# A change to a kernel

A Trainium2 kernel in raw Bass. Each change is traced through the code before it is run; then its result is given, and at the end why.

## The inputs

From the reference program:

~~~python
kernel_name = 'mk_gnn_resnorm_d1_gnn_r32_6c48cc'
~~~

The reference program's inputs, by name, type and shape:

~~~text
x: float32 [3125, 128]
src: int32 [100000]
dst: int32 [100000]
L0_gnn_Wq: float32 [2, 128, 128]
L0_gnn_bq: float32 [2, 128]
L0_gnn_Wk: float32 [2, 128, 128]
L0_gnn_bk: float32 [2, 128]
L0_gnn_Wv: float32 [2, 128, 128]
L0_gnn_bv: float32 [2, 128]
L0_gnn_Wo: float32 [2, 128, 128]
L0_gnn_bo: float32 [2, 128]
L0_gnn_Wpos: float32 [2, 128, 128]
L0_gnn_bpos: float32 [2, 128]
L0_gnn_Wdeg: float32 [2, 1, 128]
L0_gnn_bdeg: float32 [2, 128]
L0_gnn_ln1_g: float32 [2, 128]
L0_gnn_ln1_b: float32 [2, 128]
L0_gnn_ln2_g: float32 [2, 128]
L0_gnn_ln2_b: float32 [2, 128]
L0_gnn_W1: float32 [2, 128, 512]
L0_gnn_b1: float32 [2, 512]
L0_gnn_W2: float32 [2, 512, 128]
L0_gnn_b2: float32 [2, 128]
~~~

## The kernel

This version passes the check below. Parts that the changes do not touch are left out, as marked.

~~~python
import math
import numpy as np
import concourse.bass as bass
from concourse import mybir
from contextlib import ExitStack
F32 = mybir.dt.float32
BF16 = mybir.dt.bfloat16
I32 = mybir.dt.int32
ALU = mybir.AluOpType
ACT = mybir.ActivationFunctionType
AX = mybir.AxisListType
N, E, D, H, L, FF = 3125, 100000, 128, 8, 2, 512
HD = D // H
P = 128
NT = -(-N // P)
NLAST = N - (NT - 1) * P
GC = 8
GE = GC * P
NG = -(-E // GE)
ELAST = E - (NG - 1) * GE
LAST_CHUNKS = -(-ELAST // P)
MW = D + H
SLOTS = 4
# ... lines 24 to 29 stand in the diff
HI = -(-N // (2 * LO)) * 2
EC = NG * GC
ER = E // P
EREST = E - P * ER
HB = 28
NHB = EC // HB
HOTS = 3
# ... lines 37 to 42 left out
FIRST_SLOT, SLOT_END = 24, 48
NSLOT = SLOT_END - FIRST_SLOT
TAIL = 3
PAD = 16
# ... lines 47 to 50 left out
TOFF = 32
FAR = 1 << 20
MAXPAIRS = NG * NT
# ... lines 54 to 60 stand in the diff
        def sb(name, shape, dt=F32):
            return ctx.enter_context(nc.sbuf_tensor(name, shape, dt))
        def sem(name):
            return ctx.enter_context(nc.semaphore(name))
# ... lines 65 to 72 left out
        qkv = sb("qkv", [P, NT, 3 * D])
        q_parts = sb("q_parts", [P, NT, 3 * D], BF16)
        acc = sb("acc", [P, NT, MW])
# ... lines 76 to 102 left out
        wfold = sb("wfold", [P, L, 3 * D])
        degw = sb("degw", [P, L, 3 * D])
        wo = sb("wo", [P, L, D])
        w1g = sb("w1g", [P, L, FF])
# ... lines 107 to 127 left out
        dev = sb("dev", [P, NT])
        dev2 = sb("dev2", [P, NT])
        degn = sb("degn", [P, NT])
# ... lines 131 to 137 stand in the diff
        def row_buf(k, dt=F32):
            return kv_flat[0:NG, k * GE:(k + 1) * GE].bitcast(dt) if dt != F32 else kv_flat[0:NG, k * GE:(k + 1) * GE]
        src_i, dst_i, src_f, dst_f, dst_back = row_buf(0, I32), row_buf(1, I32), row_buf(2), row_buf(6), row_buf(7)
# ... lines 141 to 159 left out
        src_hi = hotT[:, :, :].rearrange("p b e -> p (b e)")[:, 0:2 * EC].rearrange("p (c two) -> p c two", two=2)
        src_ci = prod[:, 0:EC].bitcast(I32)
        zT_all = acc[:, :, 0:D]
# ... lines 163 to 169 stand in the diff
        hid = [hid_slot[:, :]] + [kv_flat[:, u * FF:(u + 1) * FF] for u in range(1, TAIL)]
        ps = ctx.enter_context(nc.psum_tensor("ps", [P, 8, 512], F32))
        qd = ps[:, 0:2, :].rearrange("p b n -> p (b n)")
        agg = ps[:, 2, 0:MW]
        lanes = ps[:, 3, 0:P]
        shares = ps[:, 7, 0:GC * H].rearrange("p (c h) -> p c h", h=H)
        cnt = ps[:, 4, 0:2 * HI]
        tp_first = [ps[:, 5 + u, 0:P] for u in range(2)]
# ... lines 178 to 185 stand in the diff
        q_first = [ps[:, t // 4 % 4, t % 4 * D:(t % 4 + 1) * D] for t in range(NT)]
        kv_tab = [nc.dram_tensor(f"kv_tab{l}", [NT * P, 2 * D], F32) for l in range(L)]
# ... lines 188 to 204 left out
        rows_in = [sems(f"rows_in{l}_", ROWS) for l in range(L)]
# ... lines 206 to 256 left out
        evac_done = sems("evac_done")
        rs_done = sems("rs_done")
        ag_done = sems("ag_done")
# ... lines 260 to 269 left out
        z1T_done = sems("z1T_done")
# ... lines 271 to 273 left out
        x3_sum = sems("x3_sum")
        x3_first = sem("x3_first")
        x3_stats = sems("x3_stats")
        x3_moments = sems("x3_moments")
# ... lines 278 to 281 left out
        z2T_done = sem("z2T_done")
        next_ps = sem("next_ps")
# ... lines 284 to 290 left out
        def pair_words(eng, base):
            read = {}
            def word(d):
                if d not in read:
                    w = eng.value_load(pair_tab[0:1, bass.ds(base + d + 2, 1)], min_val=0, max_val=MAXPAIRS * WORD + WORD - 1)
                    least = 0 if isinstance(base, int) and base + d < 0 else 1
                    read[d] = (eng.snap((w >> WORD_BITS).with_bounds(min_val=least, max_val=MAXPAIRS)),
                               eng.snap((w & (WORD - 1)).with_bounds(min_val=1, max_val=MAXPAIRS + TOFF)))
                return read[d]
            return word
        def tile_of(eng, pr, shift):
            return eng.snap((pr + TOFF - shift).with_bounds(min_val=0, max_val=NT - 1))
# ... lines 303 to 308 stand in the diff
        def tail_start(eng):
            t = eng.value_load(slot_tab[0:1, NSLOT:NSLOT + 1], min_val=0, max_val=NT - TAIL)
            return eng.snap(t.with_bounds(min_val=0, max_val=NT - TAIL))
# ... lines 312 to 322 left out
        def at(t):
            return bass.ds(t, 1)
        @block.sync
        def _(sp):
            sp.dma_start(src_ci[:, 0:ER], src_d[0:P * ER].rearrange("(p c) -> p c", c=ER)).then_inc(src_in, 16)
            sp.wait_ge(pad_clear, 1)
            sp.dma_start(src_ci[0:EREST, ER:ER + 1], src_d[P * ER:E].rearrange("(p c) -> p c", c=1)).then_inc(src_in, 16)
# ... lines 330 to 355 left out
            for a, b in zip(TAB_PIECES, TAB_PIECES[1:]):
                sp.wait_ge(kv_done, b)
                sp.dma_start(table[:, a:b, :], qkv[:, a:b, D:3 * D]).then_inc(tab_out, 16)
            sp.wait_ge(tab_ready, 1)
            for l in range(L):
                def store(t, s, rows=P):
                    if l < L - 1:
                        to = kv_tab[l + 1][t * P:(t + 1) * P, :] if isinstance(t, int) else kv_tab[l + 1][bass.ds(t * P, P), :]
                        sp.dma_start(to, qkv[:, at(t), D:3 * D].rearrange("p o d -> p (o d)")).then_inc(row_out[l], 16)
                    else:
                        to = out_d[t * P:t * P + rows, :] if isinstance(t, int) else out_d[bass.ds(t * P, P), :]
                        sp.dma_start(to, z2[s][0:rows, :]).then_inc(row_out[l], 16)
# ... lines 368 to 372 left out
                for g in range(NG):
                    r = g % ROWS
                    if g >= ROWS:
                        sp.wait_ge(exp_done[l], max(1, g - ROWS))
                    elif l:
# ... lines 378 to 390 stand in the diff
                start = tail_start(sp)
                with sp.If(start < NT - TAIL):
                    with sp.Fori(start, NT - TAIL) as t:
# ... lines 394 to 450 left out
        def _(act):
            links = [0]
            def link(ins):
                links[0] += 1
                ins.then_inc(act_chain, 1)
                act.wait_ge(act_chain, links[0])
# ... lines 457 to 459 left out
            def normalise(t):
                after(act, tp_done, t - UN + 1)
                nc.scalar.activation(z[:, t % UN, :], x[:, t, :], ACT.Identity,
                                     bias=nmr[:, at(t)], scale=rstd[:, at(t)]).then_inc(z_done, 1)
# ... lines 464 to 474 left out
            nc.scalar.activation(dst_col[:, :, :].rearrange("p (b c) g -> p b (c g)", b=2), ps[:, 2:4, 0:4 * NG], ACT.Copy).then_inc(cols_read, 1)
            stats_sd()
            def fold(l):
                act.wait_ge(f_posT_ps, l + 1)
                nc.scalar.activation(posT, ps[:, 5, 0:P], ACT.Copy).then_inc(f_posT, 1)
# ... lines 480 to 482 left out
                nc.scalar.activation(wd_bc, ones[:, :], ACT.Copy, scale=vecs[:, l, 6:7]).then_inc(f_cols, 1)
                act.wait_ge(f_w_ps, l + 1)
                nc.scalar.activation(w_scaled, ps[:, 6, 0:3 * D], ACT.Copy, scale=vecs[:, l, 0:1]).then_inc(f_w, 1)
# ... lines 486 to 489 left out
                nc.scalar.activation(w1g[:, l, :], w1, ACT.Copy, scale=vecs[:, l, 2:3]).then_inc(f_done, 1)
            fold(0)
            act.wait_ge(nmr_done, 1)
            for s in range(NT + 1):
                if s < NT:
                    normalise(s)
                if s >= 1:
                    t = s - 1
                    act.wait_ge(tp_done, t + 1)
                    nc.scalar.activation(zT_all[:, t, :], tp_first[t % 2], ACT.Copy).then_inc(zT_done, 1)
            act.wait_ge(sq_sum, 1)
            nc.scalar.activation(dcol[:, 1:2], ps[:, 7, 0:1], ACT.Sqrt, scale=1.0 / (N - 1)).then_inc(deg_sd, 1)
            for l in range(1, L):
                fold(l)
            for l in range(L):
                def copy_agT(n, s, banks):
                    act.wait_ge(agT_ps[l], n + 1)
                    nc.scalar.activation(agT[s], banks["agT"], ACT.Copy).then_inc(agT_done[l], 1)
                def inverse_root(n, s, which, moments, log, scale):
                    act.wait_ge(moments, n + 1)
                    nc.scalar.activation(spot[:, s, which, 8:9], spot[:, s, which, 7:8], ACT.Ln, bias=eps_col[:, :]).then_inc(log, 1)
                    act.wait_ge(log, n + 1)
                    nc.scalar.activation(spot[:, s, which, 9:10], spot[:, s, which, 8:9], ACT.Exp, scale=-0.5).then_inc(scale, 1)
                def scale_x2(n, s):
                    inverse_root(n, s, 0, x2_moments[l], x2_log[l], x2_scale[l])
                def scale_x3(n, s):
# ... lines 516 to 522 stand in the diff
                        last = nc.scalar.activation(hid[s][:, c * P:(c + 1) * P], banks["h"][c], ACT.Gelu, bias=b1f[:, l, c:c + 1])
                    last.then_inc(h_done[l], 1)
# ... lines 525 to 531 stand in the diff
                if l:
                    act.wait_ge(layer_done, l)
                with act.Fori(0, NU) as i:
                    tb = bass.ds(UN * i, UN)
                    if l == 0:
                        act.wait_ge(qkv_done, UN * i + UN)
                    nc.scalar.activation(q_parts[:, tb, 0:D], qkv[:, tb, 0:D], ACT.Copy).then_inc(q_part[0], 1)
                with act.Fori(0, NU) as i:
                    tb = bass.ds(UN * i, UN)
                    act.wait_ge(q_rest, l * NU + i + 1)
                    nc.scalar.activation(q_parts[:, tb, D:2 * D], acc[:, tb, 0:D], ACT.Copy).then_inc(q_part[1], 1)
# ... lines 543 to 546 left out
                def one_hots(word, d, r, n):
                    a = word(d - 1)[0]
                    b, shift = word(d)
                    act.wait_ge(rows_in[l][r], 16 * (n + 1))
                    with act.Fori(a, b) as pr:
                        t = tile_of(act, pr, shift)
                        act.wait_ge(hotT_ready[l], pr + 1)
                        nc.scalar.activation(dist[:, :], dst_rows[:, r, :], ACT.Abs, bias=neg_node[:, at(t)]).then_inc(dist_done[l], 1)
                        act.wait_ge(dist_done[l], pr + 1)
                        act.wait_ge(hotT_used[l], pr + 1)
                        nc.scalar.activation(hotT[:, bass.ds(pr % 2, 1), :], dist[:, :], ACT.Relu, bias=1.0, scale=-1.0).then_inc(hotT_ready[l], 1)
                def weights(u, g):
                    act.wait_ge(att_done[l], g + 1)
                    nc.scalar.activation(msg[:, u % 2, :, D:MW], att[:, :].rearrange("p (c h) -> p c h", h=H), ACT.Exp,
                                         scale=1.0 / SCALE)
                    nc.scalar.activation(shares, att[:, :].rearrange("p (c h) -> p c h", h=H), ACT.Exp,
                                         scale=1.0 / SCALE).then_inc(exp_done[l], 1)
                word = pair_words(act, 0)
                one_hots(word, 0, 0, 0)
                act.wait_ge(self_att, l + 1)
# ... lines 567 to 610 stand in the diff
                        n = early_number(act, t)
                        copy_agT(n, 0, in_slot)
                        scale_x2(n, 0)
                        copy_z1T(n, 0, in_slot)
# ... lines 615 to 633 left out
        def _(dve):
            links = [0]
            def link(ins):
                links[0] += 1
                ins.then_inc(chain, 1)
                dve.wait_ge(chain, links[0])
            def tile_stats(t):
                nc.vector.bn_stats(stats[:, at(t), :], x[:, at(t), :]).then_inc(st_done, 1)
            def variance():
# ... lines 643 to 645 left out
                nc.vector.tensor_tensor(sq_dev[:, :], stats[:, :, 2], stats[:, :, 5], ALU.add).then_inc(mv_done, 1)
# ... lines 647 to 650 left out
                nc.vector.scalar_tensor_tensor(out=var[:, :], in0=sq_dev[:, :], scalar=1.0 / D, in1=gap2[:, :],
                                               op0=ALU.mult, op1=ALU.add).then_inc(mv_done, 1)
            def scales():
# ... lines 654 to 658 left out
                nc.vector.tensor_scalar(nmr[:, :], nmr[:, :], 1.0, None, ALU.add).then_inc(nmr_done, 1)
            nc.vector.memset(src_ci[:, ER:EC], -1).then_inc(pad_clear, 1)
# ... lines 661 to 671 left out
            def hot_block(k):
                dve.wait_ge(hot_used, k + 1)
                for hots, parts, n in ((hot_lo, src_lo, LO), (hot_hi, src_hi, HI)):
                    last = nc.vector.tensor_tensor(hots[k % HOTS].rearrange("p c (n two) -> p c n two", two=2),
                                                   spread(lo_ref[:, 0:n // 2, :], 1, HB),
                                                   spread(parts[:, k * HB:(k + 1) * HB, :], 2, n // 2), ALU.is_equal)
                last.then_inc(hot_ready, 1)
            def tile_counts():
# ... lines 680 to 688 left out
                nc.vector.scalar_tensor_tensor(out=npair[:, :], in0=tiles[:, 1:2], scalar=1.0, in1=tiles[:, 0:1],
                                               op0=ALU.add, op1=ALU.subtract).then_inc(npair_ready, 1)
            def slot_words_out():
                low = ps[0:1, 7, 384:384 + NG]
                a, b = 2 * FIRST_SLOT, 2 * SLOT_END
                numbers = lane_row[0:1, FIRST_SLOT:SLOT_END]
# ... lines 695 to 702 stand in the diff
                    old, new = slot_f[k % 2], slot_f[(k + 1) % 2]
                    link(nc.vector.tensor_tensor(new[:, PAD:PAD + NSLOT], old[:, PAD:PAD + NSLOT],
                                                 old[:, PAD - (1 << k):PAD + NSLOT - (1 << k)], ALU.min))
                link(nc.vector.memset(slot_row[:, 0:1], 0.0))
# ... lines 707 to 713 stand in the diff
            def pair_words_out():
                dve.wait_ge(pair_ps, 1)
                first_ps, count_ps, tile_ps = (ps[0:1, 7, 128 * k:128 * k + NG] for k in (1, 2, 3))
                link(nc.vector.memset(pair_f[:, 2, :], float(TOFF)))
# ... lines 718 to 734 left out
            dve.wait_ge(hot_used, NHB + HOTS)
# ... lines 736 to 745 left out
            nc.vector.tensor_reduce(dcol[:, 0:1], dev2[:, :], AX.X, ALU.add).then_inc(sq_ready, 1)
# ... lines 747 to 750 left out
            for t in range(NT):
                dve.wait_ge(qkv_ps, t + 1)
                nc.vector.scalar_tensor_tensor(out=qkv[:, t, D:3 * D], in0=degw[:, 0, D:3 * D], scalar=degn[:, t:t + 1],
                                               in1=kv_first[t % 4], op0=ALU.mult, op1=ALU.add).then_inc(kv_done, 1)
# ... lines 755 to 763 left out
            for l in range(L):
# ... lines 765 to 799 left out
                def evacuate(end, shift):
                    t = tile_of(dve, end - 1, shift)
                    dve.wait_ge(agg_done[l], end)
                    dve.wait_ge(evac_done[l], end + 1)
                    nc.vector.tensor_tensor(acc[:, at(t), :], acc[:, at(t), :],
                                            agg.unsqueeze(1), ALU.add).then_inc(evac_done[l], 1)
                def one_hot(u, g, t):
                    nc.vector.scalar_tensor_tensor(out=hot[:, u % 2, :, :], in0=dst_col[:, :, at(g)].broadcast_to([P, GC, P]),
                                                   scalar=neg_base[:, at(t)], in1=spread(lanes, 1, GC),
                                                   op0=ALU.add, op1=ALU.is_equal).then_inc(hot_done[l], 1)
# ... lines 810 to 816 left out
                def share_out(t, n, s):
                    nc.vector.reciprocal(rsum[:, s, :], acc[:, at(t), D:MW].rearrange("p o h -> p (o h)")).then_inc(rs_done[l], 1)
                    dve.wait_ge(rs_done[l], n + 1)
                    nc.vector.tensor_tensor(ag[s].rearrange("p (h d) -> p h d", d=HD),
                                            acc[:, at(t), 0:D].rearrange("p o (h d) -> p (o h) d", d=HD),
                                            spread(rsum[:, s, :], 2, HD), ALU.mult).then_inc(ag_done[l], 1)
                def moments(n, s, which, source, summed, stats_done, moments_done):
                    settle(dve)
                    dve.wait_ge(summed, n + 1)
                    nc.vector.bn_stats(spot[:, s, which, 0:6], source).then_inc(stats_done, 1)
                    settle(dve)
                    dve.wait_ge(stats_done, n + 1)
                    nc.vector.bn_aggr(spot[:, s, which, 6:8], spot[:, s, which, 0:6]).then_inc(moments_done, 1)
                def add_attention(t, n, s, banks):
                    dve.wait_ge(o_ps[l], n + 1)
                    nc.vector.tensor_tensor(x2[s].unsqueeze(1), x_in_l[:, at(t), :], banks["o"].unsqueeze(1), ALU.add).then_inc(x2_sum[l], 1)
                    moments(n, s, 0, x2[s], x2_sum[l], x2_stats[l], x2_moments[l])
                def normalise_x2(n, s):
                    dve.wait_ge(x2_scale[l], n + 1)
                    nc.vector.tensor_scalar(z1[s], x2[s], spot[:, s, 0, 6:7], spot[:, s, 0, 9:10],
                                            ALU.subtract, ALU.mult).then_inc(z1_done[l], 1)
                def add_ffn(t, n, s, banks):
                    dve.wait_ge(y_ps[l], n + 1)
                    if l < L - 1:
# ... lines 841 to 856 stand in the diff
                    nc.vector.tensor_scalar(z2[s].unsqueeze(1), source, spot[:, s, 1, 6:7], spot[:, s, 1, 9:10],
                                            ALU.subtract, ALU.mult).then_inc(z2_done[l], 1)
                def next_row(t, n, s, banks, before=None):
                    if l < L - 1:
                        dve.wait_ge(next_ps, n + 1)
                        before = n if before is None else before
                        if not isinstance(before, int) or before > 0:
# ... lines 864 to 886 stand in the diff
                    nc.vector.tensor_tensor(prod[:, :].rearrange("p (c d) -> p c d", d=D), kv[:, u, :, 0:D],
                                            qd.rearrange("p (c d) -> p c d", d=D), ALU.mult).then_inc(prod_done[l], 1)
                    dve.wait_ge(prod_done[l], g + 1)
                    nc.vector.tensor_reduce(dots[:, :], prod[:, :].rearrange("p (n d) -> p n d", d=HD), AX.X, ALU.add).then_inc(dot_done[l], 1)
                    dve.wait_ge(dot_done[l], g + 1)
                    nc.vector.tensor_tensor(not_nan[:, :], dots[:, :], dots[:, :], ALU.is_equal)
# ... lines 893 to 921 stand in the diff
                with dve.Fori(1, 2 * FIRST_SLOT // SLOTS) as i:
                    word = pair_words(dve, SLOTS * i)
# ... lines 924 to 939 stand in the diff
                settle(dve)
                dve.wait_ge(evac_done[l], end + 2)
# ... lines 942 to 969 left out
        def _(pe):
            MM = nc.tensor.matmul
# ... lines 972 to 974 left out
            def count(k):
                pe.wait_ge(hot_ready, k + 1)
                for c in range(0, HB, 2):
                    last = MM(cnt, hot_lo[k % HOTS][:, c:c + 2, :], hot_hi[k % HOTS][:, c:c + 2, :], start=False, stop=True, skip_group_check=True)
                last.then_inc(hot_used, 1)
            def row_transposes():
                pe.wait_ge(src_rows, 2)
                for which, bank, done in ((src_f, 0, src_T), (dst_f, 2, dst_T)):
                    for c in range(GC):
                        last = nc.tensor.transpose(ps[:, bank + c // 4, (c % 4) * NG:(c % 4 + 1) * NG], which[:, c * P:(c + 1) * P], ident[0:NG, 0:NG])
# ... lines 985 to 999 left out
            def fold_biases(l):
# ... lines 1001 to 1006 left out
                for c in range(FC):
                    MM(ps[:, 6, c:c + 1], w1[:, c * P:(c + 1) * P], vecs[:, l, 3:4], start=True, stop=False)
                    last = MM(ps[:, 6, c:c + 1], b1_row[:, c * P:(c + 1) * P], ones[0:1, 0:1], start=False, stop=True)
# ... lines 1010 to 1025 left out
            MM(ps[:, 7, 0:1], ones[:, :], dcol[:, 0:1], start=True, stop=True).then_inc(sq_sum, 1)
            pe.wait_ge(cols_read, 2)
            pe.wait_ge(f_done, 1)
            for t in range(NT):
                pe.wait_ge(zT_done, t + 1)
                after(pe, kv_done, t - 3)
                MM(kv_first[t % 4], zT_all[:, t, :], wfold[:, 0, D:3 * D], start=True, stop=True).then_inc(qkv_ps, 1)
            pe.wait_ge(kv_done, NT)
            for t in range(NT):
# ... lines 1035 to 1038 left out
                last = MM(q_first[t], zT_all[:, t, :], wfold[:, 0, 0:D], start=True, stop=True)
                if t % 4 == 3 or t == NT - 1:
                    last.then_inc(q_ps, 1)
# ... lines 1042 to 1045 left out
            for l in range(L):
                pe.wait_ge(kept_in[l], 16 * KEPT_LOADS)
                def transpose_ag(n, s, banks):
                    pe.wait_ge(ag_done[l], n + 1)
                    nc.tensor.transpose(banks["agT"], ag[s], ident[:, :]).then_inc(agT_ps[l], 1)
                def project_out(n, s, banks):
                    pe.wait_ge(agT_done[l], n + 1)
                    MM(banks["o"], agT[s], wo[:, l, :], start=True, stop=False)
                    MM(banks["o"], ones[0:1, :], bo_row[:, l, :], start=False, stop=True).then_inc(o_ps[l], 1)
                def transpose_z1(n, s, banks):
                    pe.wait_ge(z1_done[l], n + 1)
                    nc.tensor.transpose(banks["z1T"], z1[s], ident[:, :]).then_inc(z1T_ps[l], 1)
# ... lines 1058 to 1064 stand in the diff
                    for c in range(FC):
                        MM(banks["y"], hid[s][:, c * P:(c + 1) * P], w2[:, l, c, :], start=(c == 0), stop=False)
                    MM(banks["y"], ones[0:1, :], b2_row[:, l, :], start=False, stop=True).then_inc(y_ps[l], 1)
                def transpose_z2(n, s, banks):
                    if l < L - 1:
                        pe.wait_ge(z2_done[l], n + 1)
                        nc.tensor.transpose(banks["z2T"], z2[s], ident[:, :]).then_inc(z2T_ps, 1)
# ... lines 1072 to 1078 stand in the diff
                    def gather_pair(pr, first):
                        t = tile_of(pe, pr, shift)
                        pe.wait_ge(hotT_ready[l], pr + 2)
                        for c in range(GC):
                            for k in range(3):
                                last = MM(qd[:, c * P:(c + 1) * P], hotT[:, bass.ds(pr % 2, 1), c * P:(c + 1) * P],
                                          q_parts[:, at(t), k * D:(k + 1) * D], start=first and c % 4 == 0 and k == 0,
                                          stop=True, skip_group_check=True)
                        last.then_inc(hotT_used[l], 1)
# ... lines 1088 to 1091 left out
                def sum_pair(u, pr):
                    pe.wait_ge(hot_done[l], pr + 1)
                    pe.wait_ge(evac_done[l], pr + 2)
                    for c in range(GC):
                        last = MM(agg, hot[:, u % 2, c, :], msg[:, u % 2, c, :], start=(c == 0), stop=(c == GC - 1))
                    last.then_inc(agg_done[l], 1)
                def sum_further(u, a, b):
# ... lines 1099 to 1127 stand in the diff
                for g in range(SLOTS):
                    pe_group(g, g, word, g)
                with pe.Fori(1, 2 * FIRST_SLOT // SLOTS) as i:
                    word = pair_words(pe, SLOTS * i)
                    for u in range(SLOTS):
# ... lines 1133 to 1147 stand in the diff
                    with pe.Fori(start, NT - TAIL) as t:
                        n = early_number(pe, t)
                        for part in (transpose_ag, project_out, transpose_z1, hidden, project_ffn, transpose_z2, project_next):
                            part(n, 0, in_slot)
# ... lines 1152 to 1155 left out
_WEIGHTS = ["Wq", "bq", "Wk", "bk", "Wv", "bv", "Wo", "bo", "Wpos", "bpos", "Wdeg", "bdeg",
            "ln1_g", "ln1_b", "ln2_g", "ln2_b", "W1", "b1", "W2", "b2"]
def kernel(**inputs):
# ... lines 1159 to 1169 left out
    weights = {k: given(f"L0_gnn_{k}") for k in _WEIGHTS}
# ... lines 1171 to 1174 left out
~~~

## The check

Each version is built for the chip and then run in the instruction-level simulator with its race detector on. The run must end, and the outputs must be finite and agree with the reference within bounds. A version can fail by a data race, a semaphore race, a deadlock, NaN or inf, wrong values, a read of memory that it has not written, or a refusal by the build. The simulator fills memory that was never written with NaN and refuses most reads of bytes that still belong to an earlier tile.

## Change 1, to the kernel above

~~~diff
--- before.py
+++ after.py
@@ -24,6 +24,7 @@
 ROWS = 3
 TURN = 2 * ROWS
 UN = 5
+DOZEN = 12
 NU = NT // UN
 FC = FF // P
 LO = 64
@@ -54,7 +55,7 @@
 WORD_BITS = 12
 WORD = 1 << WORD_BITS
 assert MAXPAIRS + TOFF < WORD and MAXPAIRS * WORD < 1 << 24
-assert 2 * SLOT_END + 2 == NG and FIRST_SLOT % 6 == 0 and 2 * PAD >= NSLOT and NT % UN == 0 and NHB * HB == EC and HB % 2 == 0 and ER < EC and NG % SLOTS == 2
+assert 2 * SLOT_END + 2 == NG and 2 * FIRST_SLOT % DOZEN == 0 and 2 * SLOT_END % DOZEN == 0 and 2 * PAD >= NSLOT and NT % UN == 0 and NHB * HB == EC and HB % 2 == 0 and ER < EC and NG % SLOTS == 2
 def gnn_program(nc, x_d, src_d, dst_d, W, out_d):
     ctx = ExitStack()
     with ctx:
@@ -131,7 +132,7 @@
         dcol = sb("dcol", [P, 4])
         z = sb("z", [P, UN, D])
         rsum = sb("rsum", [P, TAIL, H])
-        one_of_each = {name: sb(name, [P, D]) for name in ("ag", "agT", "x2", "z2", "zT")}
+        one_of_each = {name: sb(name, [P, D]) for name in ("ag", "agT", "x2", "x3", "z1T", "z2", "z2T")}
         spot = sb("spot", [P, TAIL, 2, 10])
         slot_tab = sb("slot_tab", [1, NSLOT + 2], I32)
         kv_flat = kv[:, :, :, :].rearrange("p s c d -> p (s c d)")
@@ -163,7 +164,7 @@
         self_dots, self_ok, self_clip, self_scores = (
             hot[:, 0, :, :].rearrange("p c n -> p (c n)")[:, k * NT * H:(k + 1) * NT * H] for k in range(4))
         hid_slot = sb("hid_slot", [P, FF])
-        ag, agT, x2, z2, zT = (
+        ag, agT, x2, x3, z1T, z2, z2T = (
             [one[:, :]] + [kv_flat[:, TAIL * FF + (k * TAIL + f) * D:TAIL * FF + (k * TAIL + f + 1) * D] for f in range(1, TAIL)]
             for k, one in enumerate(one_of_each.values()))
         z1 = [z[:, f, :] for f in range(TAIL)]
@@ -178,8 +179,8 @@
         kv_first = [ps[:, u, 0:2 * D] for u in range(4)]
         def bank(b, n):
             return ps[:, b, 0:n]
-        in_slot = {"agT": bank(5, P), "o": bank(5, P), "z1T": bank(4, P), "h": [ps[:, 5, c * P:(c + 1) * P] for c in range(FC)],
-                   "y": bank(6, P), "z2T": bank(4, P), "qkv": bank(6, 3 * D)}
+        in_slot = {"agT": bank(5, P), "o": bank(5, P), "z1T": bank(5, P), "h": [ps[:, 6, c * P:(c + 1) * P] for c in range(FC)],
+                   "y": bank(6, P), "z2T": bank(4, P), "qkv": bank(4, 3 * D)}
         in_tail = [{"agT": bank(2 * f, P), "o": bank(2 * f + 1, P), "z1T": bank(2 * f, P),
                     "h": [ps[:, 2 * f + 1, c * P:(c + 1) * P] for c in range(FC)],
                     "y": bank(2 * f, P), "z2T": bank(2 * f + 1, P), "qkv": bank(2 * f, 3 * D)} for f in range(TAIL)]
@@ -303,6 +304,10 @@
         def after(eng, semaphore, n):
             if not isinstance(n, int) or n > 0:
                 eng.wait_ge(semaphore, n)
+        def not_before(slot, n):
+            return not isinstance(slot, int) or slot >= n
+        def opens(slot):
+            return not isinstance(slot, int) or slot < NSLOT
         def slot_tile(eng, j):
             t = eng.value_load(slot_tab[0:1, bass.ds(j, 1)], min_val=0, max_val=NT - 2)
             return eng.snap(t.with_bounds(min_val=0, max_val=NT - 2))
@@ -378,13 +383,13 @@
                         sp.wait_ge(exp_done[l - 1], NG)
                     rows = min(GE, E - g * GE)
                     sp.dma_start(dst_rows[:, r, 0:rows], dst_d[g * GE:g * GE + rows].partition_broadcast(P)).then_inc(rows_in[l][r], 16)
-                    k = (g - 7) // 2
-                    if g % 2 and FIRST_SLOT <= k < SLOT_END:
+                    k = (g - 8) // 2
+                    if g % 2 == 0 and FIRST_SLOT <= k < SLOT_END:
                         n = k - FIRST_SLOT
                         ready(n + 1)
                         stored(n)
                         store(slot_tile(sp, n), 0)
-                for n in range(NSLOT - 2, NSLOT):
+                for n in range(NSLOT - 3, NSLOT):
                     ready(n + 1)
                     stored(n)
                     store(slot_tile(sp, n), 0)
@@ -516,7 +521,7 @@
                     inverse_root(n, s, 1, x3_moments[l], x3_log[l], x3_scale[l])
                 def copy_z1T(n, s, banks):
                     act.wait_ge(z1T_ps[l], n + 1)
-                    nc.scalar.activation(zT[s], banks["z1T"], ACT.Copy).then_inc(z1T_done[l], 1)
+                    nc.scalar.activation(z1T[s], banks["z1T"], ACT.Copy).then_inc(z1T_done[l], 1)
                 def gelu(n, s, banks):
                     act.wait_ge(h_ps[l], n + 1)
                     for c in range(FC):
@@ -525,7 +530,7 @@
                 def copy_z2T(n, s, banks):
                     if l < L - 1:
                         act.wait_ge(z2T_ps, n + 1)
-                        nc.scalar.activation(zT[s], banks["z2T"], ACT.Identity, bias=1.0).then_inc(z2T_done, 1)
+                        nc.scalar.activation(z2T[s], banks["z2T"], ACT.Identity, bias=1.0).then_inc(z2T_done, 1)
                 def log_and_exp():
                     nc.scalar.preload_act_table_set("natural_log_exp_and_others")
                 log_and_exp()
@@ -567,44 +572,39 @@
                 nc.scalar.activation(acc[:, :, D:MW], self_scores.rearrange("p (t h) -> p t h", h=H), ACT.Exp,
                                      scale=1.0 / SCALE).then_inc(self_exp, 1)
                 one_hots(word, 1, 1, 0)
-                def plain_group(word, d, g, u, r, n):
+                def edge_group(word, d, g, u, r, n, slot=None):
+                    even, odd = (slot is not None and u % 2 == k for k in (0, 1))
+                    if even and not_before(slot, 1):
+                        copy_z1T(slot - 1, 0, in_slot)
+                    if even and not_before(slot, 2):
+                        copy_z2T(slot - 2, 0, in_slot)
                     weights(u, g)
-                    if not isinstance(g, int) or g + 2 < NG:
-                        one_hots(word, d + 2, r, n)
-                def odd_group(word, d, g, u, r, n, slot):
-                    scale_x2(slot, 0)
-                    weights(u, g)
-                    copy_z1T(slot, 0, in_slot)
-                    gelu(slot, 0, in_slot)
-                    log_and_exp()
-                    if not isinstance(g, int) or g + 2 < NG:
-                        one_hots(word, d + 2, r, n)
-                def even_group(word, d, g, u, r, n, slot, first=False, last=False):
-                    weights(u, g)
-                    if not first:
+                    if odd and not_before(slot, 1):
                         scale_x3(slot - 1, 0)
-                        copy_z2T(slot - 1, 0, in_slot)
-                    if not last:
+                    if odd and opens(slot):
+                        scale_x2(slot, 0)
+                    if even and opens(slot):
                         copy_agT(slot, 0, in_slot)
+                    if even and not_before(slot, 1):
+                        gelu(slot - 1, 0, in_slot)
+                        log_and_exp()
                     if not isinstance(g, int) or g + 2 < NG:
                         one_hots(word, d + 2, r, n)
                 with act.Fori(0, 2 * FIRST_SLOT // TURN) as i:
                     word = pair_words(act, TURN * i)
                     for u in range(TURN):
-                        plain_group(word, u, TURN * i + u, u, (u + 2) % ROWS, TURN // ROWS * i + (u + 2) // ROWS)
-                def slots_of(base, i, number, first=False):
-                    word = pair_words(act, base)
+                        edge_group(word, u, TURN * i + u, u, (u + 2) % ROWS, TURN // ROWS * i + (u + 2) // ROWS)
+                word = pair_words(act, 0)
+                for g in range(2 * FIRST_SLOT, 2 * FIRST_SLOT + TURN):
+                    edge_group(word, g, g, g, (g + 2) % ROWS, (g + 2) // ROWS, slot=g // 2 - FIRST_SLOT)
+                with act.Fori(2 * FIRST_SLOT // TURN + 1, 2 * SLOT_END // TURN) as i:
+                    word = pair_words(act, TURN * i)
+                    number = act.snap((TURN // 2 * i - FIRST_SLOT).with_bounds(min_val=TURN // 2, max_val=NSLOT - TURN // 2))
                     for u in range(TURN):
-                        r, n = (u + 2) % ROWS, TURN // ROWS * i + (u + 2) // ROWS
-                        if u % 2:
-                            odd_group(word, u, base + u, u, r, n, number + u // 2)
-                        else:
-                            even_group(word, u, base + u, u, r, n, number + u // 2, first=first and u == 0)
-                slots_of(2 * FIRST_SLOT, 2 * FIRST_SLOT // TURN, 0, first=True)
-                with act.Fori(2 * FIRST_SLOT // TURN + 1, 2 * SLOT_END // TURN) as i:
-                    slots_of(TURN * i, i, act.snap((TURN // 2 * i - FIRST_SLOT).with_bounds(min_val=TURN // 2, max_val=NSLOT - TURN // 2)))
-                even_group(None, 0, NG - 2, 0, 0, 0, NSLOT, last=True)
-                plain_group(None, 0, NG - 1, 1, 0, 0)
+                        edge_group(word, u, TURN * i + u, u, (u + 2) % ROWS, TURN // ROWS * i + (u + 2) // ROWS, slot=number + u // 2)
+                for g in range(NG - 2, NG):
+                    edge_group(None, g, g, g, 0, 0, slot=NSLOT)
+                copy_z2T(NSLOT - 1, 0, in_slot)
                 start = tail_start(act)
                 with act.If(start < NT - TAIL):
                     with act.Fori(start, NT - TAIL) as t:
@@ -695,8 +695,8 @@
                 for buf in slot_f:
                     link(nc.vector.memset(buf[:, 0:PAD], 1.0 - FIRST_SLOT))
                 least = slot_f[0][:, PAD:PAD + NSLOT]
-                link(nc.vector.tensor_copy(least, low[:, a:b:2]))
-                link(nc.vector.tensor_tensor(least, least, low[:, a + 1:b:2], ALU.min))
+                link(nc.vector.tensor_copy(least, low[:, a - 1:b - 1:2]))
+                link(nc.vector.tensor_tensor(least, least, low[:, a:b:2], ALU.min))
                 link(nc.vector.scalar_tensor_tensor(out=least, in0=least, scalar=float(NT - 2), in1=numbers,
                                                     op0=ALU.min, op1=ALU.subtract))
                 for k in range(5):
@@ -707,7 +707,7 @@
                 link(nc.vector.tensor_tensor(slot_row[:, 1:NSLOT + 1], slot_f[1][:, PAD:PAD + NSLOT], numbers, ALU.add))
                 last = slot_row[:, NSLOT:NSLOT + 1]
                 link(nc.vector.tensor_scalar(last, last, float(NT - TAIL), None, ALU.min))
-                for g in (NG - 2, NG - 1):
+                for g in range(2 * SLOT_END - 1, NG):
                     link(nc.vector.tensor_tensor(last, last, low[:, g:g + 1], ALU.min))
                 link(nc.vector.tensor_scalar(slot_row[:, NSLOT + 1:NSLOT + 2], last, -1.0, float(NSLOT), ALU.mult, ALU.add))
                 nc.vector.tensor_copy(slot_tab[:, :], slot_row).then_inc(tab_ready, 1)
@@ -841,16 +841,16 @@
                         nc.vector.tensor_tensor(x1[:, at(t), :], x2[s].unsqueeze(1), banks["y"].unsqueeze(1), ALU.add).then_inc(x3_sum[l], 1)
                         moments(n, s, 1, x1[:, at(t), :].rearrange("p o d -> p (o d)"), x3_sum[l], x3_stats[l], x3_moments[l])
                     else:
-                        nc.vector.tensor_tensor(x2[s], x2[s], banks["y"], ALU.add).then_inc(x3_sum[l], 1)
+                        nc.vector.tensor_tensor(x3[s], x2[s], banks["y"], ALU.add).then_inc(x3_sum[l], 1)
                         dve.wait_ge(x3_sum[l], n + 1)
-                        nc.vector.tensor_tensor(x2[s].unsqueeze(1), x2[s].unsqueeze(1), x[:, at(t), :], ALU.add).then_inc(x3_first, 1)
-                        moments(n, s, 1, x2[s], x3_first, x3_stats[l], x3_moments[l])
+                        nc.vector.tensor_tensor(x3[s].unsqueeze(1), x3[s].unsqueeze(1), x[:, at(t), :], ALU.add).then_inc(x3_first, 1)
+                        moments(n, s, 1, x3[s], x3_first, x3_stats[l], x3_moments[l])
                 def normalise_x3(t, n, s, before=None):
                     dve.wait_ge(x3_scale[l], n + 1)
                     if l < L - 1:
                         source = x1[:, at(t), :]
                     else:
-                        source = x2[s].unsqueeze(1)
+                        source = x3[s].unsqueeze(1)
                         before = n if before is None else before
                         if not isinstance(before, int) or before > 0:
                             dve.wait_ge(row_out[l], 16 * before)
@@ -864,23 +864,10 @@
                             dve.wait_ge(row_out[l], 16 * before)
                         nc.vector.scalar_tensor_tensor(out=qkv[:, at(t), :], in0=degw[:, l + 1, :].unsqueeze(1), scalar=degn[:, at(t)],
                                                        in1=banks["qkv"].unsqueeze(1), op0=ALU.mult, op1=ALU.add).then_inc(next_done, 1)
-                def edge_group(u, i, g, word, d, ahead=True, slot=None, opening=False, closing=False):
+                def edge_group(u, i, g, word, d, ahead=True, slot=None):
                     half = msg[:, u % 2, :, :]
                     b, shift = word(d)
-                    odd = slot is not None and u % 2 == 1
-                    even = slot is not None and u % 2 == 0
-                    if even:
-                        if not opening:
-                            passed = slot_tile(dve, slot - 1)
-                        if not closing:
-                            current = slot_tile(dve, slot)
-                    if odd:
-                        if not closing:
-                            current = slot_tile(dve, slot)
-                        if not opening:
-                            next_row(slot_tile(dve, slot - 1), slot - 1, 0, in_slot)
-                        if not closing:
-                            add_attention(current, slot, 0, in_slot)
+                    even, odd = (slot is not None and u % 2 == k for k in (0, 1))
                     last_group = isinstance(g, int) and g == NG - 1
                     dve.wait_ge(kv_in[l][u], 16 * (GC * i + (LAST_CHUNKS if last_group else GC)))
                     dve.wait_ge(hotT_used[l], b + 2)
@@ -893,29 +880,33 @@
                     nc.vector.tensor_scalar(clipped[:, :], dots[:, :], CLIP * SCALE, -CLIP * SCALE, ALU.min, ALU.max).then_inc(mask_done[l], 1)
                     dve.wait_ge(mask_done[l], g + 1)
                     nc.vector.tensor_tensor(att[:, :], clipped[:, :], not_nan[:, :], ALU.mult).then_inc(att_done[l], 1)
-                    if odd and not closing:
-                        normalise_x2(slot, 0)
-                    if even and not opening:
+                    if even and opens(slot):
+                        share_out(slot_tile(dve, slot), slot, 0)
+                        dve.wait_ge(ag_done[l], slot + 1)
+                    if odd and not_before(slot, 1):
+                        passed = slot_tile(dve, slot - 1)
                         add_ffn(passed, slot - 1, 0, in_slot)
+                    if odd and opens(slot):
+                        add_attention(slot_tile(dve, slot), slot, 0, in_slot)
                     a, last_shift = word(d - 1)
                     opened = isinstance(g, int) and g == 0
                     if not opened:
                         further_tiles(u + 1, g - 1, word(d - 2)[0], a, last_shift)
                     one_hot(u, g, tile_of(dve, a, shift))
-                    if not opened:
-                        evacuate(a, last_shift)
                     if ahead:
                         word(d + 1)
                     dve.wait_ge(exp_done[l], g + 1)
                     nc.vector.tensor_tensor(half[:, :, 0:D].rearrange("p c (h d) -> p c h d", d=HD),
                                             kv[:, u, :, D:2 * D].rearrange("p c (h d) -> p c h d", d=HD),
                                             spread(shares, 3, HD), ALU.mult).then_inc(msg_done[l], 1)
-                    if even:
-                        if not opening:
-                            normalise_x3(passed, slot - 1, 0)
-                        if not closing:
-                            dve.wait_ge(evac_done[l], a + 2)
-                            share_out(current, slot, 0)
+                    if not opened:
+                        evacuate(a, last_shift)
+                    if odd and not_before(slot, 1):
+                        normalise_x3(passed, slot - 1, 0)
+                    if odd and opens(slot):
+                        normalise_x2(slot, 0)
+                    if even and not_before(slot, 2):
+                        next_row(slot_tile(dve, slot - 2), slot - 2, 0, in_slot)
                 word = pair_words(dve, 0)
                 for g in range(SLOTS):
                     edge_group(g, 0, g, word, g)
@@ -924,16 +915,17 @@
                     for u in range(SLOTS):
                         edge_group(u, i, SLOTS * i + u, word, u, ahead=u < SLOTS - 1)
                 word = pair_words(dve, 0)
-                for g in range(2 * FIRST_SLOT, 2 * FIRST_SLOT + SLOTS):
-                    edge_group(g % SLOTS, g // SLOTS, g, word, g, slot=g // 2 - FIRST_SLOT, opening=g < 2 * FIRST_SLOT + 2)
-                with dve.Fori(2 * FIRST_SLOT // SLOTS + 1, NG // SLOTS) as i:
-                    word = pair_words(dve, SLOTS * i)
-                    number = dve.snap((SLOTS // 2 * i - FIRST_SLOT).with_bounds(min_val=SLOTS // 2, max_val=NSLOT - SLOTS // 2))
-                    for u in range(SLOTS):
-                        edge_group(u, i, SLOTS * i + u, word, u, ahead=u < SLOTS - 1, slot=number + u // 2)
+                for g in range(2 * FIRST_SLOT, 2 * FIRST_SLOT + DOZEN):
+                    edge_group(g % SLOTS, g // SLOTS, g, word, g, slot=g // 2 - FIRST_SLOT)
+                with dve.Fori(2 * FIRST_SLOT // DOZEN + 1, 2 * SLOT_END // DOZEN) as i:
+                    word = pair_words(dve, DOZEN * i)
+                    number = dve.snap((DOZEN // 2 * i - FIRST_SLOT).with_bounds(min_val=DOZEN // 2, max_val=NSLOT - DOZEN // 2))
+                    for u in range(DOZEN):
+                        edge_group(u % SLOTS, DOZEN // SLOTS * i + u // SLOTS, DOZEN * i + u, word, u, ahead=u < DOZEN - 1, slot=number + u // 2)
                 word = pair_words(dve, 0)
                 for g in range(NG - 2, NG):
-                    edge_group(g % SLOTS, g // SLOTS, g, word, g, ahead=g < NG - 1, slot=NSLOT, closing=True)
+                    edge_group(g % SLOTS, g // SLOTS, g, word, g, ahead=g < NG - 1, slot=NSLOT)
+                next_row(slot_tile(dve, NSLOT - 1), NSLOT - 1, 0, in_slot)
                 end, shift = word(NG - 1)
                 further_tiles(NG - 1, NG - 1, word(NG - 2)[0], end, shift)
                 evacuate(end, shift)
@@ -1058,7 +1050,7 @@
                 def hidden(n, s, banks):
                     pe.wait_ge(z1T_done[l], n + 1)
                     for c in range(FC):
-                        last = MM(banks["h"][c], w1g[:, l, c * P:(c + 1) * P], zT[s], start=True, stop=True)
+                        last = MM(banks["h"][c], w1g[:, l, c * P:(c + 1) * P], z1T[s], start=True, stop=True)
                     last.then_inc(h_ps[l], 1)
                 def project_ffn(n, s, banks):
                     pe.wait_ge(h_done[l], n + 1)
@@ -1072,7 +1064,7 @@
                 def project_next(n, s, banks):
                     if l < L - 1:
                         pe.wait_ge(z2T_done, n + 1)
-                        MM(banks["qkv"], zT[s], wfold[:, l + 1, :], start=True, stop=True).then_inc(next_ps, 1)
+                        MM(banks["qkv"], z2T[s], wfold[:, l + 1, :], start=True, stop=True).then_inc(next_ps, 1)
                 def gather_q(u, g, a, b, shift):
                     if not (isinstance(g, int) and g == 0):
                         pe.wait_ge(prod_done[l], g)
@@ -1099,29 +1091,28 @@
                     with pe.If(b > a + 1):
                         with pe.Fori(a + 1, b) as pr:
                             sum_pair(u, pr)
-                def pe_group(u, g, word, d, more=True, slot=None, opening=False, closing=False):
-                    odd = slot is not None and u % 2 == 1 and not closing
-                    even = slot is not None and u % 2 == 0
+                def pe_group(u, g, word, d, more=True, slot=None):
+                    even, odd = (slot is not None and u % 2 == k for k in (0, 1))
                     if more:
                         gather_q(u + 1, g + 1, word(d)[0], *word(d + 1))
                     if not (isinstance(g, int) and g == 0):
                         sum_further(u + 1, word(d - 2)[0], word(d - 1)[0])
-                    if odd:
-                        transpose_z1(slot, 0, in_slot)
-                        hidden(slot, 0, in_slot)
+                    if even and not_before(slot, 1):
+                        hidden(slot - 1, 0, in_slot)
+                    if even and opens(slot):
+                        transpose_ag(slot, 0, in_slot)
+                    if even and not_before(slot, 2):
+                        project_next(slot - 2, 0, in_slot)
                     pe.wait_ge(msg_done[l], g + 1)
                     sum_pair(u, word(d - 1)[0])
-                    if odd:
-                        project_ffn(slot, 0, in_slot)
-                    if even:
-                        if not opening:
-                            transpose_z2(slot - 1, 0, in_slot)
-                        if not closing:
-                            transpose_ag(slot, 0, in_slot)
-                        if not opening:
-                            project_next(slot - 1, 0, in_slot)
-                        if not closing:
-                            project_out(slot, 0, in_slot)
+                    if even and not_before(slot, 1):
+                        project_ffn(slot - 1, 0, in_slot)
+                    if even and opens(slot):
+                        project_out(slot, 0, in_slot)
+                    if odd and not_before(slot, 1):
+                        transpose_z2(slot - 1, 0, in_slot)
+                    if odd and opens(slot):
+                        transpose_z1(slot, 0, in_slot)
                 word = pair_words(pe, 0)
                 pe.wait_ge(q_part[2], l * NU + NU)
                 gather_q(0, 0, word(-1)[0], *word(0))
@@ -1133,15 +1124,16 @@
                         pe_group(u, SLOTS * i + u, word, u)
                 word = pair_words(pe, 0)
                 for g in range(2 * FIRST_SLOT, 2 * FIRST_SLOT + SLOTS):
-                    pe_group(g % SLOTS, g, word, g, slot=g // 2 - FIRST_SLOT, opening=g < 2 * FIRST_SLOT + 2)
+                    pe_group(g % SLOTS, g, word, g, slot=g // 2 - FIRST_SLOT)
                 with pe.Fori(2 * FIRST_SLOT // SLOTS + 1, NG // SLOTS) as i:
                     word = pair_words(pe, SLOTS * i)
                     number = pe.snap((SLOTS // 2 * i - FIRST_SLOT).with_bounds(min_val=SLOTS // 2, max_val=NSLOT - SLOTS // 2))
                     for u in range(SLOTS):
                         pe_group(u, SLOTS * i + u, word, u, slot=number + u // 2)
                 word = pair_words(pe, 0)
-                pe_group(0, NG - 2, word, NG - 2, slot=NSLOT, closing=True)
-                pe_group(1, NG - 1, word, NG - 1, more=False)
+                for g in range(NG - 2, NG):
+                    pe_group(g % SLOTS, g, word, g, more=g < NG - 1, slot=NSLOT)
+                project_next(NSLOT - 1, 0, in_slot)
                 sum_further(1, word(NG - 2)[0], word(NG - 1)[0])
                 start = tail_start(pe)
                 with pe.If(start < NT - TAIL):
~~~

### Trace

1. The diff in order.
   - `DOZEN = 12` and a new assert.
   - `one_of_each` has seven names instead of five (`x3`, `z1T`, `z2T` for `zT`), with matching `kv_flat` pieces.
   - `in_slot`: agT, o, z1T in bank 5; h, y in bank 6; z2T, qkv in bank 4.
   - Helpers `not_before` and `opens`.
   - SP: slot stores move to even groups, and three trail.
   - ACT: one `edge_group` replaces plain/odd/even.
   - Slot table: `low` pairs shift by one group.
   - DVE: `add_ffn` uses `x3`; `share_out` moves before the evacuation, which moves behind `msg_done`; the loop becomes 12 groups long.
   - PE: the slot stages are spread over three slots.

2. Constants: NT=25, NG=98, NSLOT=24. 48%12=0, 96%12=0, 2*48+2=98. The assert holds.

3. SBUF: two more `[P, D]` fp32 tiles add 1 KiB per partition. The last tail piece (k=6, f=2) ends at 1536+21*128=4224 of kv_flat's 4*8*256=8192. It reaches kv slot 2 (from 4096). Who else holds it? Group 94 is slot 2's last user, and its DVE reads come before the tail on the same in-order queue. Its z2T piece is consumed by `project_next` before `next_done`. The next layer's gather code is left out, but the rows it needs are stored from that result.

4. Slot table. `low[a-1:b-1:2]` is 47,49..93 and `low[a:b:2]` is 48..94, 24 each. The last entry takes 95, 96, 97, so every late group is covered. Does this match the moved `share_out`? In group g=2k it runs before `further_tiles(..., g-1, ...)`, when pairs up to group g-2 are evacuated. Pending groups begin at 2k-1, exactly the first column used. Slot 0 at g=48 has 46 done and checks 47, 48; slot 23 at g=94 checks 93, 94. A tile not ready is repeated by the table, so the early result is overwritten. One PSUM input per instruction stays legal.

5. The removed `dve.wait_ge(evac_done[l], a + 2)` before `share_out`: is the acc read now unordered? The last evacuation was issued in group g-1. Group g then waits `prod_done`, `dot_done` and `mask_done`, increments of later DVE instructions. DVE is a strict FIFO by the Trainium skill (PSUM page), and `not_nan` is covered through `mask_done` in the same way. The RAW is covered by a semaphore wait. The following `ag_done` wait closes the WAR with the later evacuation.

6. Evacuation after the message product: `sum_pair(g)` waits both `msg_done` g+1 and `evac_done`. DVE's evacuate waits `agg_done` for group g-1, which PE sums in `sum_pair` of group g-1 and, for further tiles, in `sum_further` of group g, both before waiting for group g's msg. No cycle. ACT's `weights(g)` writes half g%2 of msg after `att_done` g+1, which follows the evacuation of g-2 in group g-1.

7. Even group, slot s, by hand at g=52, s=2. ACT: copy_z1T(1), copy_z2T(0), weights, copy_agT(2), gelu(1), one_hots(54). PE: gather 53, sum_further 51, hidden(1), transpose_ag(2), project_next(0), sum_pair, project_ffn(1), project_out(2). DVE: attention, share_out(2), message, evacuate, next_row(0). copy_z1T(1) needs transpose_z1(1), the end of PE group 51; copy_z2T(0) needs transpose_z2(0), also group 51. Then hidden, transpose_ag, copy_agT and gelu follow in compatible order.

8. Odd g=53: DVE add_ffn(1), add_attention(2), message, evacuate, normalise_x3(1), normalise_x2(2). y_ps and o_ps come from the end of PE group 52. ACT runs weights before scale_x3 and scale_x2, so `exp_done` does not wait on them. PE ends with transpose_z2(1), transpose_z1(2), the same order as DVE. Could `one_hots` stall this? ACT's one_hots(55) comes after the scales, and PE needs it only in group 54. No cycle is found.

9. PSUM banks. Bank 5: transpose_ag → copy_agT → project_out → add_attention → normalise_x2 → transpose_z1 → copy_z1T → hidden's wait → next transpose_ag, one chain. Bank 6: hidden → gelu → project_ffn → add_ffn; the next hidden waits z1T_done, behind z1_done, behind add_ffn on DVE. Bank 4: transpose_z2 → copy_z2T → project_next → next_row; the next transpose_z2 waits z2_done, issued after next_row on DVE. Each reader is done before the next writer. qd (0, 1), agg (2), lanes (3), shares (7) are disjoint. The `start=(c==0)` group in bank 6 and the h groups are closed before another opens.

10. Buffers. x2: add_ffn(s-1) reads it before add_attention(s) overwrites it, hence `x3`. z1T: copy_z1T(s-1) follows gelu(s-2), which had h_ps of the last reader. z2T: copy_z2T(s-2) waits for a PE transpose after project_next(s-3). hid, agT, ag, z1, z2 are ordered similarly through h_ps, agT_ps, o_ps, but z2 in the last layer through row_out. The `spot` halves are rewritten only after their normalise. The Gelu table is followed by `log_and_exp()` before the next Exp.

11. SP: g=2k+8, first 56 (n=0), last 96 (n=20); then 21, 22, 23. Middle case n=5, k=29: the store comes at g=66 and needs `exp_done` 63. next_row(5) is in group 62; next_row(6), group 64, waits row_out 16*6. SP needs weights(62), next_row(5) and the earlier stores, so it issues before that. In the last layer normalise_x3(6) is in group 63 and again needs the store after weights(62). The row load for 67, behind the store, is wanted by ACT group 65. No deadlock.

12. Loop ends. DVE Fori i=5..7 covers 60..95, number 6..18; kv index 3i+u//4 is g//4. ACT i=9..15 covers 54..95, number 3..21. PE starts at number 2, so slot-2 is at least 0. Closing group 96: next_row(22), hidden(23), gelu(23), project_ffn(23); group 97: add_ffn(23), normalise_x3(23), transpose_z2(23); then copy_z2T, project_next, next_row for 23. Each of 24 slots gets every stage once.

13. Register use: DVE now holds up to 15 pair words per body. Does it run out? The register limit is not printed, and the Trainium skill does not say.

14. The riskiest new access is `share_out` reading acc before the evacuation; the `mask_done` wait and the columns `low[:, a - 1:b - 1:2]` close it. Nothing found fails; the forecast is a pass, with register pressure and left-out lines as the remaining doubt.

Verdict before the run: it passes the check (chance of passing: 80 in 100).

### Result

The version passed the check.

## Why change 1 passed

A near version failed with a data race:

~~~text
RaceCondition: Single-core race (core 0)
WRITE(acc) without proper synchronization with prior op READ(acc) which is DVE instruction #951, but this WRITE is only synchronized with DVE instructions through #950.
Prior Instruction I-18275 : DVE TensorTensor out=[dt.float32@ag_set:[[128, 128], [1, 128]]] in=[dt.float32@acc_set:R[DVE_tmp_18278][[3400, 128], [1, 128]], dt.float32@rsum_set:[[24, 128], [1, 8], [0, 16]]] op=AluOpType.mult  update:S[ag_done0]++1
[cut]
~~~

From that version to this one (the hunks that bear on the fault; 8 others are left out):

~~~diff
--- before.py
+++ after.py
@@ -869,10 +881,11 @@
                     dve.wait_ge(mask_done[l], g + 1)
                     nc.vector.tensor_tensor(att[:, :], clipped[:, :], not_nan[:, :], ALU.mult).then_inc(att_done[l], 1)
-                    if even and slot < NSLOT:
+                    if even and opens(slot):
                         share_out(slot_tile(dve, slot), slot, 0)
-                    if odd and slot > 0:
+                        dve.wait_ge(ag_done[l], slot + 1)
+                    if odd and not_before(slot, 1):
                         passed = slot_tile(dve, slot - 1)
                         add_ffn(passed, slot - 1, 0, in_slot)
-                    if odd and slot < NSLOT:
+                    if odd and opens(slot):
                         add_attention(slot_tile(dve, slot), slot, 0, in_slot)
                     a, last_shift = word(d - 1)
@@ -889,9 +902,9 @@
                     if not opened:
                         evacuate(a, last_shift)
-                    if odd and slot > 0:
+                    if odd and not_before(slot, 1):
                         normalise_x3(passed, slot - 1, 0)
-                    if odd and slot < NSLOT:
+                    if odd and opens(slot):
                         normalise_x2(slot, 0)
-                    if even and slot > 1:
+                    if even and not_before(slot, 2):
                         next_row(slot_tile(dve, slot - 2), slot - 2, 0, in_slot)
                 word = pair_words(dve, 0)
~~~

The weak place is `share_out` moved ahead of the evacuation. Its last instruction reads `acc[:, at(t), 0:D]` and increments `ag_done`; later in the same group `evacuate` writes `acc`. Both tile indices are register-held.

The new line `dve.wait_ge(ag_done[l], slot + 1)`, directly behind `share_out`, orders the read before that write.

The near version lacks it. Its message names the prior read: a DVE TensorTensor with output `ag_set`, inputs `acc_set` and `rsum_set`, incrementing `ag_done0`. It says the later write is synchronized only through #950, one instruction short of #951; #950 is likely the reciprocal that the `rs_done` wait covers. The writer's line is cut, so `evacuate` is the likely one. The message supplies the rule: a DVE write to `acc` must be synchronized with the earlier DVE read; queue order alone was not accepted.

In the old kernel `share_out` ended the even group, behind that group's evacuation. Before the next one, `add_attention` waited on `o_ps`, which follows `ag_done` through PE and ACT. With the new order the evacuation comes before `add_attention`, so that protection is gone and the direct wait replaces it.

Whether the near version would go wrong on a chip is not run.

The trace in hindsight. Step 5 decided it: it closes the write-after-read with "The later evacuation" ordered by the following `ag_done` wait, the line the near version lacks. Step 13's "up to 15 pair words per body" holds for the unrolled opening: there `ahead` stays true and the offsets run from 46 to 60, which is 15. In the loop, with u from 0 to 11 and `ahead=u < DOZEN - 1`, they run from -2 to 11, which is 14. Step 14 is false in naming the `mask_done` wait and the `low` columns as what closes the riskiest access; the near run shows that `ag_done` is what the evacuation needs. The pass settles the open doubt about registers for the build. Step 4's claim on repeated tiles and step 3's remark on the next layer rest partly on left-out lines.

To carry over. When a read of an accumulator is moved ahead of a later write by the same engine, check that between the two stands an explicit drain, or a wait on the increment of that read or of a later compute instruction of that engine, or a chain from one of these. In this detector DVE queue order did not replace it.
